# Double-buffering the reloaded q tiles in the second pass (q_in, its loads and its gpsimd readers)

A Trainium2 kernel in raw Bass, reviewed for correctness before it was run.

## The reference

~~~python
import numpy as np
import jax
import jax.numpy as jnp
def _softmax(x, axis=-1):
    return jax.nn.softmax(x, axis=axis)
def _gelu(x):
    return jax.nn.gelu(x, approximate=True)
def _silu(x):
    return jax.nn.silu(x)
def _sigmoid(x):
    return jax.nn.sigmoid(x)
def _layernorm(x, axis=-1, eps=1e-05):
    m = jnp.mean(x, axis=axis, keepdims=True)
    v = jnp.var(x, axis=axis, keepdims=True)
    return (x - m) / jnp.sqrt(v + eps)
def _scatter_add(tgt, idx, src, axis=0):
    return tgt.at[idx].add(src)
def _segment_sum(src, seg, n):
    return jax.ops.segment_sum(src, seg, n)
kernel_name = 'mk_adaln_d1_jaxref_r2_60d3a0'
def setup_inputs(seed: int=0):
    np.random.seed(seed)
    _w = jnp.asarray
    def _L0_attn_setup():
        import jax, jax.numpy as jnp
        import numpy as np
        EMBED_DIM = 512
        NUM_HEADS = 16
        HEAD_DIM = EMBED_DIM // NUM_HEADS
        def _feature_map(x):
            return jax.nn.elu(x) + 1.0
        def _split_heads(x, bsz, seq_len):
            return x.reshape(bsz, seq_len, NUM_HEADS, HEAD_DIM).transpose(0, 2, 1, 3)
        key = jax.random.key(seed)
        ks = jax.random.split(key, 9)
        s = 0.02
        E = EMBED_DIM
        return {'hidden_states': jax.random.normal(ks[0], (4, 2048, E), dtype=jnp.float32), 'Wq': jax.random.normal(ks[1], (E, E), dtype=jnp.float32) * s, 'bq': jnp.zeros((E,), dtype=jnp.float32), 'Wk': jax.random.normal(ks[2], (E, E), dtype=jnp.float32) * s, 'bk': jnp.zeros((E,), dtype=jnp.float32), 'Wv': jax.random.normal(ks[3], (E, E), dtype=jnp.float32) * s, 'bv': jnp.zeros((E,), dtype=jnp.float32), 'Wo': jax.random.normal(ks[4], (E, E), dtype=jnp.float32) * s, 'bo': jnp.zeros((E,), dtype=jnp.float32)}
    _L0_attn_in = _L0_attn_setup()
    def _L0_ffn_setup():
        import jax, jax.numpy as jnp
        import numpy as np
        B, S, H, DV = (4, 2048, 512, 512)
        E, INNER, P, K = (8, 32, 8, 2)
        def _ln(v, g, b, eps=1e-05):
            m = jnp.mean(v, axis=-1, keepdims=True)
            var = jnp.var(v, axis=-1, keepdims=True)
            return (v - m) * jax.lax.rsqrt(var + eps) * g + b
        key = jax.random.key(seed)
        ks = jax.random.split(key, 8)
        sc = lambda d: 1.0 / np.sqrt(d)
        return {'x': jax.random.normal(ks[0], (B, S, H), jnp.float32), 'Wv': jax.random.normal(ks[1], (DV, H), jnp.float32) * sc(H), 'bv': jnp.zeros((DV,), jnp.float32), 'Wg': jax.random.normal(ks[2], (E, DV), jnp.float32) * sc(DV), 'bg': jnp.zeros((E,), jnp.float32), 'Wp': jax.random.normal(ks[3], (E, P, DV), jnp.float32) * sc(DV), 'alpha': jnp.zeros((), jnp.float32), 'g_r': jnp.ones((E,), jnp.float32), 'b_r': jnp.zeros((E,), jnp.float32), 'g_c': jnp.ones((E,), jnp.float32), 'b_c': jnp.zeros((E,), jnp.float32), 'W1': jax.random.normal(ks[4], (E, INNER, DV), jnp.float32) * sc(DV), 'b1': jnp.zeros((E, INNER), jnp.float32), 'W2': jax.random.normal(ks[5], (E, DV, INNER), jnp.float32) * sc(INNER), 'b2': jnp.zeros((E, DV), jnp.float32)}
    _L0_ffn_in = _L0_ffn_setup()
    _L0_c = _w((lambda *s: np.random.randn(*s).astype(np.float32) * 0.05)(1, 512))
    _L0_wmod = _w((lambda *s: np.random.randn(*s).astype(np.float32) * 0.05)(512, 6 * 512) * 512 ** (-0.5))
    _d = {'L0_attn_hidden_states': _L0_attn_in['hidden_states'], 'L0_attn_Wq': _L0_attn_in['Wq'], 'L0_attn_bq': _L0_attn_in['bq'], 'L0_attn_Wk': _L0_attn_in['Wk'], 'L0_attn_bk': _L0_attn_in['bk'], 'L0_attn_Wv': _L0_attn_in['Wv'], 'L0_attn_bv': _L0_attn_in['bv'], 'L0_attn_Wo': _L0_attn_in['Wo'], 'L0_attn_bo': _L0_attn_in['bo'], 'L0_ffn_Wv': _L0_ffn_in['Wv'], 'L0_ffn_bv': _L0_ffn_in['bv'], 'L0_ffn_Wg': _L0_ffn_in['Wg'], 'L0_ffn_bg': _L0_ffn_in['bg'], 'L0_ffn_Wp': _L0_ffn_in['Wp'], 'L0_ffn_alpha': _L0_ffn_in['alpha'], 'L0_ffn_g_r': _L0_ffn_in['g_r'], 'L0_ffn_b_r': _L0_ffn_in['b_r'], 'L0_ffn_g_c': _L0_ffn_in['g_c'], 'L0_ffn_b_c': _L0_ffn_in['b_c'], 'L0_ffn_W1': _L0_ffn_in['W1'], 'L0_ffn_b1': _L0_ffn_in['b1'], 'L0_ffn_W2': _L0_ffn_in['W2'], 'L0_ffn_b2': _L0_ffn_in['b2'], 'L0_c': _L0_c, 'L0_wmod': _L0_wmod}
    _x0 = _d['L0_attn_hidden_states']
    _d['L0_attn_hidden_states'] = jax.random.normal(jax.random.fold_in(jax.random.key(seed), 1), (1, 8192, 512), dtype=_x0.dtype)
    del _x0
    return _d
def reference(L0_attn_hidden_states, L0_attn_Wq, L0_attn_bq, L0_attn_Wk, L0_attn_bk, L0_attn_Wv, L0_attn_bv, L0_attn_Wo, L0_attn_bo, L0_ffn_Wv, L0_ffn_bv, L0_ffn_Wg, L0_ffn_bg, L0_ffn_Wp, L0_ffn_alpha, L0_ffn_g_r, L0_ffn_b_r, L0_ffn_g_c, L0_ffn_b_c, L0_ffn_W1, L0_ffn_b1, L0_ffn_W2, L0_ffn_b2, L0_c, L0_wmod):
    def _L0_attn_ref(hidden_states, Wq, bq, Wk, bk, Wv, bv, Wo, bo):
        import jax, jax.numpy as jnp
        import numpy as np
        EMBED_DIM = 512
        NUM_HEADS = 16
        HEAD_DIM = EMBED_DIM // NUM_HEADS
        def _feature_map(x):
            return jax.nn.elu(x) + 1.0
        def _split_heads(x, bsz, seq_len):
            return x.reshape(bsz, seq_len, NUM_HEADS, HEAD_DIM).transpose(0, 2, 1, 3)
        bsz, tgt_len, _ = hidden_states.shape
        q = _feature_map(hidden_states @ Wq.T + bq)
        k = _feature_map(hidden_states @ Wk.T + bk)
        v = hidden_states @ Wv.T + bv
        q = _split_heads(q, bsz, tgt_len)
        k = _split_heads(k, bsz, tgt_len)
        v = _split_heads(v, bsz, tgt_len)
        KV = jnp.einsum('bhsd,bhsm->bhmd', k, v)
        Z = 1.0 / (jnp.einsum('bhsd,bhd->bhs', q, k.sum(axis=2)) + 1e-06)
        attn = jnp.einsum('bhsd,bhmd,bhs->bshm', q, KV, Z)
        attn = attn.reshape(bsz, tgt_len, EMBED_DIM)
        return attn @ Wo.T + bo
    def _L0_ffn_ref(x, Wv, bv, Wg, bg, Wp, alpha, g_r, b_r, g_c, b_c, W1, b1, W2, b2):
        import jax, jax.numpy as jnp
        import numpy as np
        B, S, H, DV = (4, 2048, 512, 512)
        E, INNER, P, K = (8, 32, 8, 2)
        def _ln(v, g, b, eps=1e-05):
            m = jnp.mean(v, axis=-1, keepdims=True)
            var = jnp.var(v, axis=-1, keepdims=True)
            return (v - m) * jax.lax.rsqrt(var + eps) * g + b
        V = jnp.einsum('bsh,dh->bsd', x, Wv) + bv
        Vf = V.reshape(-1, DV)
        r = Vf @ Wg.T + bg
        pv = jnp.einsum('epd,nd->nep', Wp, Vf)
        c = jnp.sqrt(jnp.sum(pv * pv, axis=-1)) / np.sqrt(P)
        s = _ln(r, g_r, b_r) + jax.nn.sigmoid(alpha) * _ln(c, g_c, b_c)
        topv, sel = jax.lax.top_k(s, K)
        w = jax.nn.softmax(topv, axis=-1)
        delta = jnp.zeros_like(Vf)
        for e in range(E):
            h = jax.nn.silu(Vf @ W1[e].T + b1[e])
            out = h @ W2[e].T + b2[e]
            we = jnp.sum(jnp.where(sel == e, w, 0.0), axis=-1)
            delta = delta + out * we[:, None]
        return (Vf + delta).reshape(V.shape)
    x = L0_attn_hidden_states
    mod = (_silu(L0_c) @ L0_wmod).reshape(L0_c.shape[0], 6, 1, -1)
    sa, ca, ga, sb, cb, gb = (mod[:, 0], mod[:, 1], mod[:, 2], mod[:, 3], mod[:, 4], mod[:, 5])
    ga = (2 * (ga >= 0) - 1) * jnp.maximum(jnp.abs(ga), 0.25)
    gb = (2 * (gb >= 0) - 1) * jnp.maximum(jnp.abs(gb), 0.25)
    h = _layernorm(x, axis=-1) * (1 + ca) + sa
    x = x + ga * _L0_attn_ref(h, L0_attn_Wq, L0_attn_bq, L0_attn_Wk, L0_attn_bk, L0_attn_Wv, L0_attn_bv, L0_attn_Wo, L0_attn_bo)
    h = _layernorm(x, axis=-1) * (1 + cb) + sb
    x = x + gb * _L0_ffn_ref(h, L0_ffn_Wv, L0_ffn_bv, L0_ffn_Wg, L0_ffn_bg, L0_ffn_Wp, L0_ffn_alpha, L0_ffn_g_r, L0_ffn_b_r, L0_ffn_g_c, L0_ffn_b_c, L0_ffn_W1, L0_ffn_b1, L0_ffn_W2, L0_ffn_b2)
    return x
_drawn_inputs = setup_inputs
def setup_inputs(seed=0):
    import zlib
    import numpy as np
    out = dict(_drawn_inputs(seed))
    spreads = {'L0_attn_bq': (0.0, 2.0),
     'L0_attn_bk': (0.0, 2.0),
     'L0_attn_bv': (0.0, 0.56),
     'L0_attn_bo': (0.0, 0.294),
     'L0_ffn_bv': (0.0, 0.1),
     'L0_ffn_bg': (0.0, 0.404),
     'L0_ffn_g_r': (1.0, 0.548),
     'L0_ffn_b_r': (0.0, 0.344),
     'L0_ffn_g_c': (1.0, 0.6),
     'L0_ffn_b_c': (0.0, 0.485),
     'L0_ffn_b1': (0.0, 0.689),
     'L0_ffn_b2': (0.0, 0.431)}
    factors = {'L0_attn_Wq': 21.946, 'L0_attn_Wk': 8.0, 'L0_attn_Wv': 8.0, 'L0_attn_Wo': 4.293}
    for name, (base, spread) in spreads.items():
        noise = np.random.default_rng([zlib.crc32(name.encode()), seed]).standard_normal(out[name].shape)
        drawn = base * np.exp(spread * noise) if base else spread * noise
        out[name] = jnp.asarray(drawn.astype(out[name].dtype))
    for name, factor in factors.items():
        out[name] = (out[name] * factor).astype(out[name].dtype)
    return out
~~~

## The kernel before

This version passed the check below.

Parts that the change does not touch are left out, as marked.

~~~python
from contextlib import ExitStack
import concourse.bass as bass
from concourse import mybir
ALU = mybir.AluOpType
ACT = mybir.ActivationFunctionType
AX = mybir.AxisListType
F32 = mybir.dt.float32
F32R = mybir.dt.float32r
P = 128
D = 512
KB = D // P
HEADS = 16
DH = D // HEADS
E = 8
INNER = 32
PD = 8
HID = E * INNER
PV = E * PD
C = HID + PV + E
EPS = 1e-5
SMALL_LOADS = 17
WARM_UP = 28
SENTINEL = -3.0e38
TAKEN = -3.3e38
PREP = {0: ["", "", "bk", "bq"], 3: ["v0", "v1"], 4: ["v2", "v3"], 5: ["bv", ""], 6: ["", "ga"], 7: ["o0", "o1"],
# ... lines 26 to 28 left out
PREP_STEPS = 20
def f32(ap):
    return ap.bitcast(F32)
def wait_count(eng, sem, n):
    if not isinstance(n, int) or n > 0:
        eng.wait_ge(sem, n)
def sweep(eng, step, first, last, loop_from, loop_to):
# ... lines 36 to 49 left out
def prep_job(i, n):
    jobs = PREP.get(i, []) if isinstance(i, int) else []
    return [j for j in (jobs[2:] if n == 2 else jobs[n:n + 1]) if j]
def live(t, tiles):
    return not isinstance(t, int) or 0 <= t < tiles
def landed(t, slot):
    return (t - slot) * 8 + 16
def build(nc, x, Wq, bq, Wk, bk, Wv, bv, Wo, bo, fWv, fbv, Wg, bg, Wp, alpha, g_r, b_r, g_c, b_c,
          W1, b1, W2, b2, c, wmod, out):
    T = x.shape[1] // P
    assert T % 2 == 0 and T > 24
    LOOP_A = (PREP_STEPS, T - 5)
    J = T // 2
    LOOP_B = (3, J - 3)
    xt = x.rearrange("a (t p) d -> (a t p) d", p=P)
    ot = out.rearrange("a (t p) d -> (a t p) d", p=P)
    q_dram = nc.dram_tensor("q_scratch", [T * P, D], F32, kind="Internal").ap()
    def rows(i):
        return bass.ds(i * P, P)
    ctx = ExitStack()
    with ctx:
        def sb(name, shape, dt=F32, stack=ctx):
            return stack.enter_context(nc.sbuf_tensor(name, shape, dt))
        def sem(name):
            return ctx.enter_context(nc.semaphore(name))
        ps = ctx.enter_context(nc.psum_tensor("ps", [P, 8, D], F32))
# ... lines 76 to 121 left out
        acc_k = sb("acc_k", [P, D], F32, first)
        acc_q = sb("acc_q", [P, D], F32, first)
        wm_in = sb("wm_in", [P, 2, KB, D], F32, first)
        first.close()
        v_hi = sb("v_hi", [P, KB, D], F32R)
        v_lo = sb("v_lo", [P, KB, D], F32R)
        c_hi = sb("c_hi", [P, KB, C], F32R)
        c_lo = sb("c_lo", [P, KB, C], F32R)
        w2_hi = sb("w2_hi", [P, 2, D], F32R)
        w2_lo = sb("w2_lo", [P, 2, D], F32R)
        b2st = sb("b2st", [P, 2, D], F32R)
        acc_fv = sb("acc_fv", [P, D])
        bf_row = sb("bf_row", [P, C])
        acc_c = sb("acc_c", [P, C])
        early = ExitStack()
        wq_hi = sb("wq_hi", [P, KB, D], F32R, early)
        wq_lo = sb("wq_lo", [P, KB, D], F32R, early)
        wk_hi = sb("wk_hi", [P, KB, D], F32R, early)
        wk_lo = sb("wk_lo", [P, KB, D], F32R, early)
        bk_row = sb("bk_row", [P, D], F32, early)
        bq_row = sb("bq_row", [P, D], F32, early)
        xn_hi = sb("xn_hi", [P, 2, D], F32R, early)
        xn_lo = sb("xn_lo", [P, 2, D], F32R, early)
        zk = sb("zk", [P, 2, D], F32, early)
        exp_k = sb("exp_k", [P, 2, D], F32, early)
        kf = sb("kf", [P, 2, D], F32, early)
        k_hi = sb("k_hi", [P, 2, D], F32R, early)
        k_lo = sb("k_lo", [P, 2, D], F32R, early)
        zq = sb("zq", [P, 2, D], F32, early)
        exp_q = sb("exp_q", [P, 2, D], F32, early)
        early.close()
        late = ExitStack()
        q_in = sb("q_in", [P, 2, D], F32, late)
        qks = sb("qks", [P, 2, D], F32, late)
        qz = sb("qz", [P, 2, D], F32, late)
        xb = sb("xb", [P, 2, D], F32, late)
        ks_row = sb("ks_row", [P, D], F32, late)
        g_hi = sb("g_hi", [P, KB, D], F32R, late)
        g_lo = sb("g_lo", [P, KB, D], F32R, late)
        den = sb("den", [P, 2, HEADS], F32, late)
        den_eps = sb("den_eps", [P, 2, HEADS], F32, late)
        zr = sb("zr", [P, 2, HEADS], F32, late)
        qT_hi = sb("qT_hi", [P, 2, D], F32R, late)
        qT_lo = sb("qT_lo", [P, 2, D], F32R, late)
        x1 = sb("x1", [P, 6 * D], F32, late)
        zf = sb("zf", [P, 2, C + E], F32, late)
        sq = sb("sq", [P, 2, PV], F32, late)
        th = sb("th", [P, 2, HID], F32, late)
        hz = sb("hz", [P, 2, HID], F32, late)
        c2 = sb("c2", [P, 2, E], F32, late)
        cn = sb("cn", [P, 2, E], F32, late)
        csum = sb("csum", [P, 2], F32, late)
        rsq = sb("rsq", [P, 2, 2, E], F32, late)
        rvar = sb("rvar", [P, 4], F32, late)
        rve = sb("rve", [P, 4], F32, late)
        rrs = sb("rrs", [P, 2, 2], F32, late)
        s1 = sb("s1", [P, 2, 2, E], F32, late)
        s2 = sb("s2", [P, 2, 2, E], F32, late)
        s3 = sb("s3", [P, 2, E], F32, late)
        sx = sb("sx", [P, 2, 16], F32, late)
        m8 = sb("m8", [P, 2, 8], F32, late)
        top = sb("top", [P, 2, 8], F32, late)
        marked = sb("marked", [P, 2, 16], F32, late)
        mask = sb("mask", [P, 2, E], F32, late)
        sm = sb("sm", [P, 2, E], F32, late)
# ... lines 187 to 258 left out
        qf_done = sem("qf_done")
        q_out = [sem("q_out0"), sem("q_out1")]
        bx_in = sem("bx_in")
        q_back = sem("q_back")
        qks_done = sem("qks_done")
        den_done = sem("den_done")
        deneps_done = sem("deneps_done")
        zr_done = sem("zr_done")
        qz_done = sem("qz_done")
        xb_done = sem("xb_done")
        bveps_done = sem("bveps_done")
# ... lines 270 to 285 left out
        marked_done = sem("marked_done")
        mask_done = sem("mask_done")
        wn_done = sem("wn_done")
        wsum_done = sem("wsum_done")
        winv_done = sem("winv_done")
        wt_done = sem("wt_done")
        wth_done = sem("wth_done")
        aw_done = sem("aw_done")
        qT_psum = sem("qT_psum")
        qTh_done = sem("qTh_done")
        qTl_done = sem("qTl_done")
        o_psum = sem("o_psum")
        x1_done = sem("x1_done")
        bstats_done = sem("bstats_done")
        bmv_done = sem("bmv_done")
        x2_done = sem("x2_done")
        x2T_psum = sem("x2T_psum")
        x2Th_done = sem("x2Th_done")
        x2Tl_done = sem("x2Tl_done")
        f_psum = sem("f_psum")
        zf_done = sem("zf_done")
        sq_done = sem("sq_done")
        th_done = sem("th_done")
        c2_done = sem("c2_done")
        cn_done = sem("cn_done")
        aT_psum = sem("aT_psum")
        aTh_done = sem("aTh_done")
        aTl_done = sem("aTl_done")
        y_v_done = sem("y_v_done")
        y_psum = sem("y_psum")
        fin_done = sem("fin_done")
        stored = [sem("stored0"), sem("stored1")]
        def x1_of(j, h):
            return x1[:, bass.ds(j % 3 * (2 * D) + h * D, D)]
        bank_xT = ps[:, 4, :]
        bank_k, bank_q = ps[:, 6, :], ps[:, 7, :]
        bank_qaT, bank_x2T, bank_o, bank_f = ps[:, 4, :], ps[:, 5, :], ps[:, 6, :], ps[:, 7, :]
        def bank_y(h): return ps[:, h, :]
        JOBS = ["sa", "k0", "k1", "k2", "k3", "q0", "q1", "q2", "q3"]
        BANK = dict(zip(JOBS, (0, 4, 2, 3, 1, 6, 7, 5, 0)))
        for step_jobs in PREP.values():
            JOBS += [j for j in step_jobs if j]
            BANK.update({j: 5 for j in step_jobs if j})
        BANK["bq"] = 0
        IN_LOOP = len(JOBS)
        JOBS += ["ks", "kv", "g0", "g1", "g2", "g3"]
        BANK.update(zip(JOBS[IN_LOOP:], (5, 6, 0, 1, 2, 3)))
        JOB = {j: n for n, j in enumerate(JOBS)}
        SUMMED = {j: n for n, j in enumerate(["k0", "q0", "q1", "q2", "k1", "k2", "k3", "q3", "v0", "v1", "v2", "v3"]
                                             + [j for j in JOBS if j[:3] == "cat" or j[:2] == "fv" or j[0] == "u"])}
        TAKE = {j: n for n, j in enumerate([j for j in JOBS if j not in SUMMED or j[0] == "v" or j[0] == "c"])}
        def bank(j):
            return ps[:, BANK[j], :]
        def bank_free(eng, j):
            before = [k for k in JOBS[:JOB[j]] if BANK[k] == BANK[j]]
            if before and before[-1] in TAKE:
                eng.wait_ge(prep_taken, TAKE[before[-1]] + 1)
            elif before:
                eng.wait_ge(acc_step, SUMMED[before[-1]] + 1)
        HI_JOBS = ["k0", "k1", "k2", "k3", "q0", "q1", "q2", "q3",
                   "fv0", "fv1", "fv2", "fv3", "u0", "u1", "u2", "u3", "w20", "w21", "g0", "g1", "g2", "g3"]
        HI = {j: n for n, j in enumerate(HI_JOBS)}
        TMP_JOBS = [j for j in HI_JOBS if j[0] in "fw"]
        TMP = {j: n for n, j in enumerate(TMP_JOBS)}
        block = ctx.enter_context(nc.Block())
        @block.sync
        def _(sp):
            sp.dma_start(c_col[:, 0, :], c.rearrange("a (p b) -> p (a b)", p=P)).then_inc(c_in, 16)
            sp.dma_start(xin[:, 0, :], xt[rows(0), :]).then_inc(x_in[0], 16)
            wm = wmod.rearrange("(p b) (v n) -> p b v n", p=P, n=D)
            for b in range(KB):
                sp.dma_start(wm_in[:, :, b, :], wm[:, b, 0:2, :]).then_inc(wma_in[b], 16)
            sp.dma_start(raw_k[:], Wk.rearrange("(r p) f -> p r f", p=P)).then_inc(wk_in, 16)
            sp.dma_start(xin[:, 1, :], xt[rows(1), :]).then_inc(x_in[1], 16)
            sp.dma_start(raw_q[:], Wq.rearrange("(r p) f -> p r f", p=P)).then_inc(wq_in, 16)
            def row_load(row, src, signal):
                sp.dma_start(row, src.rearrange("(a n) -> a n", a=1).to_broadcast([P, row.shape[1]])).then_inc(signal, 16)
            row_load(bk_row[:], bk, bias_in)
            row_load(bq_row[:], bq, bias_in)
            def loads(i):
                if i in (-1, 1, 3, 5):
                    v = (i + 1) // 2
                    sp.wait_ge(mod1_done, KB)
                    if v >= 2:
                        sp.wait_ge(mod2_done, KB * (v - 1))
                    sp.dma_start(wm_in[:, v % 2, :, :], wm[:, :, v + 2, :]).then_inc(wmv_in[v], 16)
                if i == T:
                    sp.wait_ge(xn_done, T)
                    bx_load(0)
                    sp.wait_ge(q_psum, T)
                    sp.wait_ge(q_out[0], 16)
                    sp.wait_ge(q_out[1], 16)
                    q_load(0)
                if i == 0:
                    sp.dma_start(raw_v[:], Wv.rearrange("(r p) f -> p r f", p=P)).then_inc(v_in, 16)
                if i == 1:
                    for row, src in ((bv_row, bv), (bo_ga, bo), (fbv_row, fbv)):
                        row_load(row[:], src, rows_in)
                if i == 2:
                    sp.dma_start(raw_o[:], Wo.rearrange("(r p) f -> p r f", p=P)).then_inc(o_in, 16)
                if i == 4:
                    sp.dma_start(raw_cat[:, 0:2, :], W1.rearrange("(r e) i d -> (e i) r d", r=2)).then_inc(cat_in, 16)
                    sp.dma_start(raw_cat[0:PV, 2, :], Wp.rearrange("e q d -> (e q) d")).then_inc(cat_in, 16)
                    sp.dma_start(raw_cat[PV:PV + E, 2, :], Wg).then_inc(cat_in, 16)
                if i == 6:
                    sp.dma_start(raw_fv[:], fWv.rearrange("(r p) f -> p r f", p=P)).then_inc(fv_in, 16)
                if i == 7:
                    for b in range(KB):
                        sp.dma_start(raw_w2[:, b, :, :], W2[:, b * P:(b + 1) * P, :].rearrange("e p i -> p e i")).then_inc(w2_in, 16)
                if i == 8:
                    sp.dma_start(bcat[:, 0:HID], b1.rearrange("(a e) i -> a (e i)", a=1).to_broadcast([P, HID])).then_inc(w2_in, 16)
                    row_load(bcat[:, HID + PV:C], bg, w2_in)
                    for n, src in enumerate((b_r, g_r, g_c, b_c)):
                        row_load(rt[:, n, :], src, w2_in)
                    sp.dma_start(al[:, 0:1], alpha.to_broadcast([P, 1])).then_inc(w2_in, 16)
                    sp.wait_ge(b2_zeroed, 1)
                    for h in range(2):
                        for r in (0, E, 32):
                            sp.dma_start(b2raw[64 * h + r:64 * h + r + E, :], b2).then_inc(w2_in, 16)
            def pair_rows(j):
                return bass.ds(j * 2 * P, 2 * P)
            def bx_load(j):
                sp.dma_start(xin[:], xt[pair_rows(j), :].rearrange("(h p) d -> p h d", p=P)).then_inc(bx_in, 16)
            def q_load(j):
                sp.dma_start(q_in[:], q_dram[pair_rows(j), :].rearrange("(h p) d -> p h d", p=P)).then_inc(q_back, 16)
            def step(i, s):
                if live(i + 4, T):
                    wait_count(sp, xn_done, i + 3)
                    sp.dma_start(xin[:, s, :], xt[rows(i + 4), :]).then_inc(x_in[s], 16)
                if isinstance(i, int):
                    loads(i)
                if live(i - 1, T):
                    sp.wait_ge(qf_done, i)
                    sp.dma_start(q_dram[rows(i - 1), :], qf[:, 1 - s, :]).then_inc(q_out[1 - s], 16)
            sweep(sp, step, -2, T, *LOOP_A)
            sp.wait_ge(q_out[0], landed(T - 2, 0))
            sp.wait_ge(q_out[1], landed(T - 1, 1))
            def step_b(j):
                if live(j + 2, J):
                    wait_count(sp, qz_done, j + 2)
                    q_load(j + 2)
                for h in range(2):
                    if live(j - 2, J):
                        sp.wait_ge(fin_done, 2 * (j - 2) + h + 1)
                        sp.dma_start(ot[rows((j - 2) * 2 + h), :], out_t[:, h, :]).then_inc(stored[h], 16)
                if live(j + 2, J):
                    wait_count(sp, xb_done, j + 2)
                    bx_load(j + 2)
            sweep_pairs(sp, step_b, -1, J + 1, *LOOP_B)
            sp.wait_ge(stored[0], landed(T - 2, 0))
            sp.wait_ge(stored[1], landed(T - 1, 1))
        @block.gpsimd
        def _(pool):
            steps = [0]
            def link(ins):
                steps[0] += 1
                ins.then_inc(pool_step, 1)
                pool.wait_ge(pool_step, steps[0])
            link(nc.gpsimd.memset(ident[:], 0.0))
            nc.gpsimd.affine_select(out=ident[:], in_=ident[:], compare_op=ALU.not_equal, fill=1.0,
                                    base=0, pattern=[[-1, P]], channel_multiplier=1).then_inc(pool_const, 1)
            link(nc.gpsimd.memset(headmask[:], 1.0))
            hm = headmask[:].rearrange("p (g d) -> p g d", d=DH)
            link(nc.gpsimd.affine_select(out=hm, in_=hm, compare_op=ALU.is_ge, fill=0.0, base=0,
                                         pattern=[[-DH, P // DH], [0, DH]], channel_multiplier=1))
            nc.gpsimd.affine_select(out=hm, in_=hm, compare_op=ALU.is_ge, fill=0.0, base=DH - 1,
                                    pattern=[[DH, P // DH], [0, DH]], channel_multiplier=-1).then_inc(pool_const, 1)
            link(nc.gpsimd.memset(ks_acc[:], 0.0))
            pool.wait_ge(dve_const, 1)
            def step(i, s):
                if live(i + 2, T):
                    wait_count(pool, veps_done, i + 3)
                    nc.gpsimd.tensor_tensor(rstd[:, s:s + 1], veps[:, s:s + 1], neg_half[:, 0:1],
                                            ALU.pow).then_inc(rstd_done, 1)
                if live(i, T):
                    pool.wait_ge(kf_done, i + 1)
                    wait_count(pool, ks_done, i)
                    nc.gpsimd.tensor_tensor(ks_acc[:], ks_acc[:], kf[:, s, :], ALU.add).then_inc(ks_done, 1)
                if live(i + 1, T):
                    pool.wait_ge(xnh_done, i + 2)
                    pool.wait_ge(xn_done, i + 2)
                    nc.gpsimd.tensor_tensor(xn_lo[:, 1 - s, :], xn[:, 1 - s, :], f32(xn_hi[:, 1 - s, :]),
                                            ALU.subtract).then_inc(xnl_done, 1)
            sweep(pool, step, -2, T - 1, *LOOP_A)
            def biased_x(j):
                pool.wait_ge(bx_in, 16 * (j + 1))
                wait_count(pool, x1_done, 2 * j)
                nc.gpsimd.tensor_tensor(xb[:], xin[:], bo_ga[:].unsqueeze(1).to_broadcast([P, 2, D]),
                                        ALU.add).then_inc(xb_done, 1)
            pool.wait_ge(weights_ready, 1)
            pool.wait_ge(q_psum, T)
            biased_x(0)
            pool.wait_ge(m_done, T)
            pool.wait_ge(qf_done, T)
            pool.wait_ge(ks_done, T)
            nc.gpsimd.memset(sx[:], SENTINEL).then_inc(b_cleared, 1)
            nc.gpsimd.memset(top[:], SENTINEL).then_inc(b_cleared, 1)
            nc.gpsimd.memset(ws[:], 0.0).then_inc(b_cleared, 1)
            pool.wait_ge(ks_row_done, 1)
            def q_times_ks(j):
                pool.wait_ge(q_back, 16 * (j + 1))
                wait_count(pool, den_done, j)
                nc.gpsimd.tensor_tensor(qks[:], q_in[:], ks_row[:].unsqueeze(1).to_broadcast([P, 2, D]),
                                        ALU.mult).then_inc(qks_done, 1)
            def step_b(j):
                first = isinstance(j, int) and j == 0
                if live(j + 1, J):
                    pool.wait_ge(zr_done, j + 2)
                    wait_count(pool, qT_psum, 2 * j + 2)
                    nc.gpsimd.tensor_tensor(
                        qz[:].rearrange("p h (n d) -> p (h n) d", d=DH),
                        q_in[:].rearrange("p h (n d) -> p (h n) d", d=DH),
                        zr[:].rearrange("p h n -> p (h n)").unsqueeze(2).to_broadcast([P, 2 * HEADS, DH]),
                        ALU.mult).then_inc(qz_done, 1)
                if live(j + 2, J) and not first:
                    q_times_ks(j + 2)
                if live(j - 1, J):
                    pool.wait_ge(c2_done, 2 * j - 1)
                    wait_count(pool, cc_done, j - 1)
                    nc.gpsimd.tensor_tensor(cn[:, 0, :], c2[:, 0, :], half[:], ALU.pow).then_inc(cn_done, 1)
                if live(j, J):
                    pool.wait_ge(bveps_done, j + 1)
                    wait_count(pool, x2_done, 2 * j)
                    nc.gpsimd.tensor_tensor(rstd[:], veps[:], neg_half[:, 0:2], ALU.pow).then_inc(brstd_done, 1)
                if live(j - 1, J):
                    pool.wait_ge(c2_done, 2 * j)
                    nc.gpsimd.tensor_tensor(cn[:, 1, :], c2[:, 1, :], half[:], ALU.pow).then_inc(cn_done, 1)
                    pool.wait_ge(rve_done, j)
                    wait_count(pool, s1_done, j - 1)
                    nc.gpsimd.tensor_tensor(rrs[:].rearrange("p h k -> p (h k)"), rve[:], neg_half[:, 0:4],
                                            ALU.pow).then_inc(rrs_done, 1)
                if live(j + 1, J) and not (isinstance(j, int) and j == -1):
                    biased_x(j + 1)
                if first:
                    q_times_ks(j + 2)
            sweep_pairs(pool, step_b, -2, J, *LOOP_B)
        @block.scalar
        def _(act):
            act.wait_ge(c_in, 16)
            nc.scalar.activation(c_col[:, 1, :], c_col[:, 0, :], ACT.Exp, scale=-1.0).then_inc(c_exp, 1)
            def hi_scaled(j, dst, col):
                act.wait_ge(prep_psum, JOB[j] + 1)
                nc.scalar.activation(dst, bank(j)[:, 0:dst.shape[1]], ACT.Copy, scale=col).then_inc(prep_hi, 1)
            def hi_tmp(j, dst):
                act.wait_ge(prep_tmp, TMP[j] + 1)
                nc.scalar.copy(dst, wtmp[:, TMP[j] % 2, :]).then_inc(prep_hi, 1)
            def prepare(i, n):
                for j in prep_job(i, n):
                    b = int(j[-1]) if j[-1].isdigit() else 0
                    if j in ("v0", "v1", "v2", "v3", "cat0", "cat1", "cat2", "cat3"):
                        act.wait_ge(prep_psum, JOB[j] + 1)
# ... lines 537 to 643 left out
        def _(dve):
# ... lines 645 to 649 left out
            def wait_apart(sem, n):
                n = n if isinstance(n, int) else dve.snap(n)
                dve.wait_ge(dve_const, 1)
                dve.wait_ge(sem, n)
# ... lines 654 to 716 left out
            def low(j, col, hi, lo):
                full(j)
                dve.wait_ge(prep_hi, HI[j] + 1)
                return nc.vector.scalar_tensor_tensor(out=lo, in0=bank(j)[:, 0:lo.shape[1]], scalar=col, in1=f32(hi),
                                                      op0=ALU.mult, op1=ALU.subtract)
            def low_k(b):
# ... lines 723 to 751 left out
            GA, SB, CB, GB = range(4)
# ... lines 753 to 771 left out
            def scaled(i):
                for j in prep_job(i, 1):
                    if j in TMP:
                        scalar = cb1_col[:, int(j[-1]):int(j[-1]) + 1] if j[:2] == "fv" else 0.5
                        full(j)
                        nc.vector.scalar_tensor_tensor(out=wtmp[:, TMP[j] % 2, :], in0=bank(j), scalar=scalar, in1=gb,
                                                       op0=ALU.mult, op1=ALU.mult).then_inc(prep_tmp, 1)
            def tmp_low(j, lo, hi):
                dve.wait_ge(prep_tmp, TMP[j] + 1)
                dve.wait_ge(prep_hi, HI[j] + 1)
                return nc.vector.tensor_tensor(lo, wtmp[:, TMP[j] % 2, :], f32(hi), ALU.subtract)
            LOGITS = slice(HID + PV, C)
            def prepare(i, n):
                for j in prep_job(i, n):
                    b = int(j[-1]) if j[-1].isdigit() else 0
                    if j == "bk":
                        continue
# ... lines 789 to 851 left out
            def step(i, s):
# ... lines 853 to 856 left out
                if live(i + 1, T):
                    xT_low(i + 1, 1 - s)
                ahead = live(i + 2, T) and not (isinstance(i, int) and i + 2 <= 2)
                if ahead:
                    statistics(i + 2, s)
                if live(i - 1, T):
                    dve.wait_ge(eq_done, i)
                    wait_count(dve, q_out[1 - s], landed(i - 1, 1 - s) - 16)
                    nc.vector.scalar_tensor_tensor(out=qf[:, 1 - s, :], in0=zq[:, 1 - s, :], scalar=0.0,
                                                   in1=exp_q[:, 1 - s, :], op0=ALU.max, op1=ALU.add).then_inc(qf_done, 1)
# ... lines 867 to 876 left out
                if live(i, T):
# ... lines 878 to 886 left out
                    nc.vector.tensor_tensor(k_lo[:, s, :], kf[:, s, :], f32(k_hi[:, s, :]), ALU.subtract).then_inc(kl_done, 1)
                if isinstance(i, int) and 1 <= i <= 2 * KB:
                    for n in (2 * i - 2, 2 * i - 1):
                        modulation(n // KB, n % KB)
                prepare(i, 1)
                prepare(i, 2)
                if isinstance(i, int) and i == 16:
                    b2_and_value_bias()
                if isinstance(i, int) and i == PREP_STEPS - 1:
                    router_constants()
            sweep(dve, step, 0, T, *LOOP_A)
# ... lines 898 to 902 left out
            full("ks")
            nc.vector.tensor_copy(ks_row[:], bank("ks")).then_inc(ks_row_done, 1)
            dve.wait_ge(ks_row_done, 1)
            for b in range(KB):
                blk = slice(b * P, (b + 1) * P)
                last = nc.vector.scalar_tensor_tensor(out=outer[:, b, :], in0=ks_row[:, blk], scalar=bvp_col[:, b:b + 1],
                                                      in1=headmask[:], op0=ALU.mult, op1=ALU.mult)
            taken_by(last, "ks")
            g_rows, bias_row = rt[:, 1:3, :].rearrange("p k e -> p (k e)"), rt[:, 4, :]
            def over(ap, shape):
                return ap.unsqueeze(2).to_broadcast(shape)
            def denominators(j):
                dve.wait_ge(qks_done, j + 1)
                nc.vector.tensor_reduce(den[:].rearrange("p h n -> p (h n)"), qks[:].rearrange("p h (n d) -> p (h n) d", d=DH),
                                        AX.X, ALU.add).then_inc(den_done, 1)
                dve.wait_ge(den_done, j + 1)
                nc.vector.tensor_scalar(den_eps[:], den[:], 1e-6, None, ALU.add).then_inc(deneps_done, 1)
                dve.wait_ge(deneps_done, j + 1)
                wait_count(dve, qz_done, j)
                nc.vector.reciprocal(zr[:], den_eps[:]).then_inc(zr_done, 1)
            full("kv")
            for b in (0, 2):
                pair = slice(b, b + 2)
                kv_step = nc.vector.tensor_tensor(kvm[:, pair, :], bank("kv")[:, b * P:(b + 2) * P].rearrange("p (b n) -> p b n", n=P),
                                                  headmask[:].unsqueeze(1).to_broadcast([P, 2, P]), ALU.mult)
                link(kv_step)
                ins = nc.vector.tensor_tensor(kvm[:, pair, :], kvm[:, pair, :], outer[:, pair, :], ALU.add)
# ... lines 930 to 979 left out
            def finished(j, h):
                t = 2 * j + h
                dve.wait_ge(y_psum, t + 1)
                if isinstance(j, int) and j == 0:
                    dve.wait_ge(q_out[h], landed(T - 2 + h, h))
                wait_count(dve, stored[h], 16 * j)
                nc.vector.tensor_tensor(out_t[:, h, :], bank_y(h),
# ... lines 987 to 1004 left out
            def scores(j):
                dve.wait_ge(rrs_done, j + 1)
                nc.vector.tensor_tensor(s1[:], zf[:, :, HID + PV:C + E].rearrange("p h (k e) -> p h k e", e=E),
                                        rrs[:].unsqueeze(3).to_broadcast([P, 2, 2, E]), ALU.mult).then_inc(s1_done, 1)
                dve.wait_ge(s1_done, j + 1)
                nc.vector.tensor_tensor(s2[:].rearrange("p h k e -> p h (k e)"), s1[:].rearrange("p h k e -> p h (k e)"),
                                        g_rows.unsqueeze(1).to_broadcast([P, 2, 2 * E]), ALU.mult).then_inc(s2_done, 1)
                dve.wait_ge(s2_done, j + 1)
                nc.vector.tensor_tensor(s3[:], s2[:, :, 0, :], s2[:, :, 1, :], ALU.add).then_inc(s3_done, 1)
                dve.wait_ge(s3_done, j + 1)
                nc.vector.tensor_tensor(sx[:, :, 0:E], s3[:], bias_row.unsqueeze(1).to_broadcast([P, 2, E]),
                                        ALU.add).then_inc(sx_done, 1)
                wait_apart(sx_done, j + 1)
# ... lines 1018 to 1027 left out
            def weights(j):
# ... lines 1029 to 1041 left out
                nc.vector.tensor_copy(ws_pair[:, :, :, 0:E].bitcast(F32R),
                                      wt[:].unsqueeze(2).to_broadcast([P, 2, 2, E])).then_inc(wth_done, 1)
                nc.vector.tensor_tensor(
                    aw[:].rearrange("p h (e i) -> p h e i", i=INNER),
                    hz[:].rearrange("p h (e i) -> p h e i", i=INNER),
                    wt[:].unsqueeze(3).to_broadcast([P, 2, E, INNER]), ALU.mult)
                dve.wait_ge(wth_done, j + 1)
                nc.vector.tensor_tensor(ws_pair[:, :, 0, E:2 * E], wt[:], ws_pair[:, :, 0, 0:E],
                                        ALU.subtract).then_inc(aw_done, 1)
            def step_b(j):
# ... lines 1052 to 1055 left out
                if live(j, J):
                    residual(j, 0)
                if isinstance(j, int) and j == 0:
                    denominators(1)
                if live(j - 1, J):
# ... lines 1061 to 1082 left out
                if live(j + 1, J):
                    qT_low(j + 1, 0)
                if isinstance(j, int) and j == -1:
                    qT_low(0, 1)
                if live(j - 1, J):
                    variances(j - 1)
                if live(j + 2, J) and not (isinstance(j, int) and j == -1):
                    denominators(j + 2)
                if live(j, J):
                    x2T_low(j, 0)
                if live(j - 1, J):
                    scores(j - 1)
                if live(j + 1, J) and not (isinstance(j, int) and j == -1):
                    qT_low(j + 1, 1)
            sweep_pairs(dve, step_b, -1, J + 1, *LOOP_B)
        @block.tensor
        def _(pe):
            pe.wait_ge(dve_const, 1)
            pe.wait_ge(pool_const, 1)
            def three(dst, parts, start, stop):
                for n, (ah, al_, bh, bl) in enumerate(parts):
                    s0 = start and n == 0
                    s1_ = stop and n == len(parts) - 1
                    nc.tensor.matmul(dst, ah, bh, start=s0, stop=False)
                    nc.tensor.matmul(dst, ah, bl, start=False, stop=False)
                    last = nc.tensor.matmul(dst, al_, bh, start=False, stop=s1_)
                return last
            def transposes(j, srcs):
                bank_free(pe, j)
# ... lines 1112 to 1117 left out
            def blocks_of(raw, fb):
                return [raw[:, r, fb * P:(fb + 1) * P] for r in range(KB)]
            def sum_rows(j, acc):
                bank_free(pe, j)
# ... lines 1122 to 1126 left out
            def columns(j, col, parts):
                for b in range(KB):
                    for n, (part, pick) in enumerate(parts):
                        last = nc.tensor.matmul(bank(j)[:, col + b:col + b + 1], part[:, b * P:(b + 1) * P], pick,
                                                start=(n == 0), stop=(n == len(parts) - 1))
                return last
            all_rows, first_row = ones[:, 0:1], ident[:, 0:1]
            pe.wait_ge(mod1_done, KB)
# ... lines 1135 to 1142 left out
            SUMS = {"ga": 0, "gb": 3}
            def prepare(i, n):
                for j in prep_job(i, n):
                    b = int(j[-1]) if j[-1].isdigit() else 0
                    if j == "bk":
                        pe.wait_ge(acc_step, SUMMED["k3"] + 1)
# ... lines 1149 to 1195 left out
            def step(i, s):
                if live(i + 1, T):
                    pe.wait_ge(xn_done, i + 2)
                    if isinstance(i, int) and i == -1:
                        pe.wait_ge(acc_step, SUMMED["k0"] + 1)
                    wait_count(pe, xTl_done, i + 1)
# ... lines 1202 to 1205 left out
                if live(i, T):
                    if isinstance(i, int) and i == 0:
                        pe.wait_ge(wlo_done, KB)
                        pe.wait_ge(acc_step, SUMMED["q0"] + 1)
# ... lines 1210 to 1214 left out
                if live(i - 1, T):
                    p = 1 - s
                    first = isinstance(i, int) and i == 1
                    final = isinstance(i, int) and i == T
                    if first:
                        pe.wait_ge(prep_taken, TAKE["bq"] + 1)
# ... lines 1221 to 1228 left out
                if live(i, T):
                    if isinstance(i, int) and i == 0:
                        pe.wait_ge(wlo_done, 2 * KB)
                        pe.wait_ge(acc_step, SUMMED["q1"] + 1)
# ... lines 1233 to 1255 left out
            def x2_blocks(h):
                return [(xT_hi[:, h, b * P:(b + 1) * P], xT_lo[:, h, b * P:(b + 1) * P]) for b in range(KB)]
            def fused_product(j, h):
                t = 2 * j + h
# ... lines 1260 to 1274 left out
            def turn(dst, src, n):
                for b in range(n):
                    blk = slice(b * P, (b + 1) * P)
                    last = nc.tensor.transpose(dst[:, blk], src[:, blk], ident[:])
                return last
            def turn_q(j, h):
                t = 2 * j + h
                pe.wait_ge(qz_done, j + 1)
                if h == 0 and live(j - 3, J):
                    pe.wait_ge(aTl_done, 2 * (j - 3) + 2)
                wait_count(pe, qTl_done, t)
                turn(bank_qaT, qz[:, h, :], KB).then_inc(qT_psum, 1)
            def turn_hidden(j, h):
                t = 2 * j + h
                pe.wait_ge(aw_done, j + 1)
                if h == 0 and live(j + 2, J):
                    pe.wait_ge(qTl_done, 2 * (j + 2) + 2)
                wait_count(pe, aTl_done, t)
# ... lines 1293 to 1300 left out
            def step_b(j):
                if isinstance(j, int) and j == 0:
                    pe.wait_ge(prep_taken, len(TAKE))
                    pe.wait_ge(weights_ready, 1)
# ... lines 1305 to 1333 left out
_INS = ["L0_attn_hidden_states", "L0_attn_Wq", "L0_attn_bq", "L0_attn_Wk", "L0_attn_bk", "L0_attn_Wv",
# ... lines 1335 to 1337 left out
def kernel(**inputs):
# ... lines 1339 to 1344 left out
    for name in _INS:
# ... lines 1346 to 1349 left out
        args.append(nc.dram_tensor(f"in_{name}_dram", a.shape, _mybir.dt.from_np(a.dtype), kind="ExternalInput").ap())
    shape = inputs["L0_attn_hidden_states"].shape
    args.append(nc.dram_tensor("out_0_dram", shape, _mybir.dt.float32, kind="ExternalOutput").ap())
    build(nc, *args)
    r = _run(nc, [arrays], core_ids=[0])
    return r.results[0]["out_0_dram"]
~~~

## The change

The second pass reads q back from `q_scratch` one pair of tiles at a time, and a single `q_in` buffer kept each reload waiting until the previous pair had been scaled into `qz`. The change gives `q_in` two slots, chosen by `j % 2` through `q_of(j)`. Pairs 0 and 1 are loaded before the second pass starts, and pair j+2 is loaded as soon as pair j has been consumed. The DRAM round trip of q is thereby hidden behind a full step of work.

~~~diff
--- before.py
+++ after.py
@@ -150,9 +150,9 @@
         zq = sb("zq", [P, 2, D], F32, early)
         exp_q = sb("exp_q", [P, 2, D], F32, early)
         early.close()
         late = ExitStack()
-        q_in = sb("q_in", [P, 2, D], F32, late)
+        q_in = sb("q_in", [P, 4 * D], F32, late)
         qks = sb("qks", [P, 2, D], F32, late)
         qz = sb("qz", [P, 2, D], F32, late)
         xb = sb("xb", [P, 2, D], F32, late)
         ks_row = sb("ks_row", [P, D], F32, late)
@@ -314,8 +314,10 @@
         y_v_done = sem("y_v_done")
         y_psum = sem("y_psum")
         fin_done = sem("fin_done")
         stored = [sem("stored0"), sem("stored1")]
+        def q_of(j):
+            return q_in[:, bass.ds(j % 2 * (2 * D), 2 * D)]
         def x1_of(j, h):
             return x1[:, bass.ds(j % 3 * (2 * D) + h * D, D)]
         bank_xT = ps[:, 4, :]
         bank_k, bank_q = ps[:, 6, :], ps[:, 7, :]
@@ -372,11 +374,12 @@
                 if i == T:
                     sp.wait_ge(xn_done, T)
                     bx_load(0)
                     sp.wait_ge(q_psum, T)
-                    sp.wait_ge(q_out[0], 16)
-                    sp.wait_ge(q_out[1], 16)
+                    sp.wait_ge(q_out[0], 32)
+                    sp.wait_ge(q_out[1], 32)
                     q_load(0)
+                    q_load(1)
                 if i == 0:
                     sp.dma_start(raw_v[:], Wv.rearrange("(r p) f -> p r f", p=P)).then_inc(v_in, 16)
                 if i == 1:
                     for row, src in ((bv_row, bv), (bo_ga, bo), (fbv_row, fbv)):
@@ -406,9 +409,10 @@
                 return bass.ds(j * 2 * P, 2 * P)
             def bx_load(j):
                 sp.dma_start(xin[:], xt[pair_rows(j), :].rearrange("(h p) d -> p h d", p=P)).then_inc(bx_in, 16)
             def q_load(j):
-                sp.dma_start(q_in[:], q_dram[pair_rows(j), :].rearrange("(h p) d -> p h d", p=P)).then_inc(q_back, 16)
+                sp.dma_start(q_of(j).rearrange("p (h d) -> p h d", d=D),
+                             q_dram[pair_rows(j), :].rearrange("(h p) d -> p h d", p=P)).then_inc(q_back, 16)
             def step(i, s):
                 if live(i + 4, T):
                     wait_count(sp, xn_done, i + 3)
                     sp.dma_start(xin[:, s, :], xt[rows(i + 4), :]).then_inc(x_in[s], 16)
@@ -421,10 +425,11 @@
             sp.wait_ge(q_out[0], landed(T - 2, 0))
             sp.wait_ge(q_out[1], landed(T - 1, 1))
             def step_b(j):
                 if live(j + 2, J):
-                    wait_count(sp, qz_done, j + 2)
-                    q_load(j + 2)
+                    if not (isinstance(j, int) and j < 0):
+                        wait_count(sp, qz_done, j + 1)
+                        q_load(j + 2)
                 for h in range(2):
                     if live(j - 2, J):
                         sp.wait_ge(fin_done, 2 * (j - 2) + h + 1)
                         sp.dma_start(ot[rows((j - 2) * 2 + h), :], out_t[:, h, :]).then_inc(stored[h], 16)
@@ -484,18 +489,18 @@
             pool.wait_ge(ks_row_done, 1)
             def q_times_ks(j):
                 pool.wait_ge(q_back, 16 * (j + 1))
                 wait_count(pool, den_done, j)
-                nc.gpsimd.tensor_tensor(qks[:], q_in[:], ks_row[:].unsqueeze(1).to_broadcast([P, 2, D]),
+                nc.gpsimd.tensor_tensor(qks[:], q_of(j).rearrange("p (h d) -> p h d", d=D), ks_row[:].unsqueeze(1).to_broadcast([P, 2, D]),
                                         ALU.mult).then_inc(qks_done, 1)
             def step_b(j):
                 first = isinstance(j, int) and j == 0
                 if live(j + 1, J):
                     pool.wait_ge(zr_done, j + 2)
                     wait_count(pool, qT_psum, 2 * j + 2)
                     nc.gpsimd.tensor_tensor(
                         qz[:].rearrange("p h (n d) -> p (h n) d", d=DH),
-                        q_in[:].rearrange("p h (n d) -> p (h n) d", d=DH),
+                        q_of(j + 1).rearrange("p (n d) -> p n d", d=DH),
                         zr[:].rearrange("p h n -> p (h n)").unsqueeze(2).to_broadcast([P, 2 * HEADS, DH]),
                         ALU.mult).then_inc(qz_done, 1)
                 if live(j + 2, J) and not first:
                     q_times_ks(j + 2)
~~~

## The check

The check is the build for the chip, then a run in the instruction-level simulator with its race detector on. The run must end, and the outputs must be finite and agree with the reference within bounds. The ways it can end:

A. it passes
B. a data race: two accesses to the same memory (SBUF, PSUM or DRAM) that nothing orders, a PSUM bank conflict among them
C. a semaphore race: a wait that different increments can meet, or an increment or clear that is not ordered with a wait and can change what the wait sees
D. deadlock or hang: instructions wait on each other for ever, whether the build finds the cycle, the simulator stops, or the run times out
E. NaN or inf turns up in an output or on the way
F. wrong values: finite, but they differ from the reference by more than the check allows
G. a read of memory that was never written or still holds another tile's data, or an access out of bounds
H. the build refuses the kernel: no space, an operand or instruction that the hardware rules do not allow, or a check of the builder such as low-precision accumulation
I. the chip stops the program with an error

## The review, before the run

**Slot reuse in q_in.** `q_load(j + 2)` overwrites the slot of pair j after `wait_count(sp, qz_done, j + 1)`, so qz(j) is complete. The other reader, `q_times_ks(j)`, precedes qz(j) through `qks_done`, `den_done`, `deneps_done` and `zr_done`. Overwriting a slot is therefore safe. `q_times_ks(j)` uses `q_of(j)` and the qz product uses `q_of(j + 1)`, which are the right indices.

**DRAM source.** Pair 1 is tiles 2 and 3, the second store on each `q_out`, so 32 is the right count. DVE rewrites a `qf` slot only after the previous store on that semaphore landed (`landed(i - 1, 1 - s) - 16`). At most one store per `q_out` is in flight, and these waits are unambiguous.

**Load count and liveness.** Loads 0 and 1 are issued in the prologue. The step at j = -1 is skipped, and j = 0 to J-3 loads pairs 2 to J-1, so there are J increments of 16. The last wait is 16*J. Load 2 needs `qz_done` 1 and load 3 needs 2, and both arrive before pool blocks on those loads. No cycle appears.

**Overlay shift.** `q_in` grows by 4 KiB, so every later `late` buffer moves over other `early` memory.
- `q_in` covers exactly `wq_hi` (0–8 KiB), which is free after `q_psum` T.
- `qks` and `qz` lie in `wq_lo`.
- `xb` moves to 16–20 KiB, inside `wk_hi`, and is written before `m_done`. PE issues the k product (bank 6) before the q product (bank 7) in each step, so `q_psum` T also covers the k reads.
- `den` and `qT_hi` reach `xn_hi`. They follow pool's `m_done` wait.
- `sx` lands in `zq`. Its memset follows `pool.wait_ge(qf_done, T)`.

The total SBUF fit cannot be fully checked because some allocations are not shown.

**Dynamic slices.** `bass.ds(j % 2 * (2 * D), 2 * D)` has the same form as the existing `x1_of`. The rearranges keep partitions in dim 0. The values and dtypes are unchanged.

**q_back, the least trusted place.** All loads still signal one semaphore: `.then_inc(q_back, 16)`. In the old code load j+2 waited for qz(j+1), which follows pool's own wait on load j+1, so only one load was ever in flight.

Now `q_load(0)` and `q_load(1)` are issued back to back. Pool's first wait is `pool.wait_ge(q_back, 16 * (j + 1))`, which is 16. Two unordered DMAs add up to 32, so a share from each can meet that wait while part of pair 0 is missing.

The first trips have the same hole. Pool finishes qz(j) and then waits for 16*(j+2) before reading pair j+1. At j = 0, finishing qz(j) is exactly what lets sync issue load j+2. With 16*(j+1) already counted, the next 16 may come from load j+1 or, in these trips, from both.

Issue order on the sync queue does not repair this. The Trainium skill's "DMA: Bandwidth & Descriptors" page says that completion is not FIFO per issuing engine. It asks for one semaphore per in-flight slot.

The rest of the kernel keeps that rule. `x_in`, `q_out`, `stored`, `wma_in` and `wmv_in` are split by slot or by load. The 17 increments of `w2_in` match `SMALL_LOADS`, which suggests they are awaited as one total. Two `q_back` semaphores, indexed by `j % 2` with per-slot counts, would restore it.

The simulator may finish load 0 first in time, but the race detector judges ordering. In the first trips nothing orders load j+2's increment after pool's wait for load j+1. An unproven read of `q_in` is the same fault seen as a data race, but the ambiguous wait comes first.

A 9%, B 7%, C 73%, D 2%, E 1%, F 1%, G 2%, H 4%, I 1%

Forecast: C

## The result

The version failed with a semaphore race.

~~~text
SemaphoreRace: Pool (I-590) waits for semaphore $169 q_back >= 16, which can be met by SP (I-244) (incremented it to 16) and also by SP (I-245) (incremented it to 32): on hardware the wait may pass after either.
~~~

## The repair

A later version passed the same check. Against the failing version:

~~~diff
--- before.py
+++ after.py
@@ -404,18 +404,19 @@
                     sp.wait_ge(b2_zeroed, 1)
                     for h in range(2):
                         for r in (0, E, 32):
                             sp.dma_start(b2raw[64 * h + r:64 * h + r + E, :], b2).then_inc(w2_in, 16)
             def pair_rows(j):
                 return bass.ds(j * 2 * P, 2 * P)
             def bx_load(j):
                 sp.dma_start(xin[:], xt[pair_rows(j), :].rearrange("(h p) d -> p h d", p=P)).then_inc(bx_in, 16)
             def q_load(j):
+                wait_count(sp, q_back, 16 * j)
                 sp.dma_start(q_of(j).rearrange("p (h d) -> p h d", d=D),
                              q_dram[pair_rows(j), :].rearrange("(h p) d -> p h d", p=P)).then_inc(q_back, 16)
             def step(i, s):
                 if live(i + 4, T):
                     wait_count(sp, xn_done, i + 3)
                     sp.dma_start(xin[:, s, :], xt[rows(i + 4), :]).then_inc(x_in[s], 16)
                 if isinstance(i, int):
                     loads(i)
                 if live(i - 1, T):
~~~

## Why

**The fault.** The change puts a second load of q in flight while both loads still raise one semaphore. The lines are `q_load(0)` followed by the new `q_load(1)`, with `.then_inc(q_back, 16)` in `q_load`. The reader is `pool.wait_ge(q_back, 16 * (j + 1))` in `q_times_ks`.

**How the message comes about.** In code order, sync issues load 0 and then load 1 with no wait between them. They fit the adjacent I-244 and I-245, which the tool says took `q_back` to 16 and to 32. Pool's first use is `q_times_ks(0)`, where 16 * (0 + 1) = 16. That is the only trip of this wait with the value 16, so it is the wait reported for I-590.

In the simulated order load 0 made 16 and load 1 made 32. Nothing forces that order. If each load has delivered part of its count, the sum can reach 16 with part of pair 0 missing.

**Why the earlier version passed.** It issued only load 0 in the prologue. Load j+2 waited for `qz_done` j+2, so qz(j+1) had finished. That product follows pool's wait for 16*(j+2), the count of loads 0 to j+1. Each load was therefore awaited before the next was issued.

**The steady state.** **The first trips.** The change also relaxes that wait to `wait_count(sp, qz_done, j + 1)`. Pool finishes qz(j) and then waits for 16*(j+2), which should mean that load j+1 has landed. At j = 0 the end of qz(j) is also what allows sync to issue load j+2. Both loads can then be in flight against that wait. The message names only the first wait, so this second place follows from the code and no message shows it.

**The repair.** It adds one line to `q_load`: `wait_count(sp, q_back, 16 * j)`. For j = 0 the helper skips the wait, because n is the integer 0. For j = 1 sync waits for 16 before issuing, so all of load 0 has counted before load 1 can add anything. For load j the count must first be 16*j, which only loads 0 to j-1 can supply.

At most one load is then in flight, and each value 16*(j+1) has one possible meaning. The line sits in `q_load`, so it covers the prologue and every later trip. It orders the DMAs themselves, so it is a cure.

The two slots remain. A load can still run while pool works on the previous pair, but two loads no longer overlap each other. In each trip that issues a load of q, sync now waits for the previous load before its later stores and `bx_load`. What that costs in time is not shown.

**Not involved.** The repair leaves `q_of`, the larger `q_in`, the shifted `late` buffers and the `q_out` waits of 32 unchanged, and that version passed. Splitting `q_back` by `j % 2` with per-slot counts should also work and would let two loads overlap, provided the parity is known where the code picks the semaphore (`j` can be a runtime value in `step_b`, and `sweep_pairs` is not shown); not run.

**Not settled.** The failing run does not show whether any value of q was actually read too early.

## On a chip

Yes, harm is possible: the Trainium skill's page "DMA: Bandwidth & Descriptors" says that two DMAs in flight on one semaphore can fill each other's count, and it reports partitions read stale on trn2 for that reason. Here pool could multiply old bytes of `q_in` by `ks_row`, giving wrong denominators with no error raised. That this kernel would do so in a given run is not shown.

## The review in hindsight

The review was right, and two steps decided it. It compared how many loads can be in flight before and after the change: "only one load was ever in flight" against "`q_load(0)` and `q_load(1)` are issued back to back". It then set the first wait, 16, beside a possible total of 32. That is exactly the pair of increments the tool names.

It also saw that issue order on the sync queue gives no completion order. It found the first trips too, where load j+2 can be issued while load j+1 may be pending.

One supporting statement is too broad. "The rest of the kernel keeps that rule" is backed by semaphores split by slot or load and by the total on `w2_in`. However, `bias_in`, `rows_in` and `cat_in` also collect several loads each, and the review does not mention them. They are sound only if awaited at their full totals, and `bx_in` is sound because its loads are kept one at a time. The forecast did not depend on this.

Its proposed remedy, two `q_back` semaphores indexed by `j % 2`, differs from the repair that passed, which keeps one semaphore and serialises the loads.

## What to carry to other kernels

When a buffer goes from one slot to two, recount how many DMAs can be in flight on its semaphore, in the prologue and in each trip. A running count such as 16*(j+1) identifies a load only while the next load cannot start before that count is reached. Check that each slot has its own semaphore with at most one load in flight on it, or that the issuer waits, itself or through another engine's wait, for the previous load's full count before it issues the next one, or that loads in flight together on one semaphore are awaited only at their full total; that the slot's readers are done before it is overwritten is a separate check. Issue order on one queue does not order completions.
